# A change to a kernel

A Trainium2 kernel in raw Bass. Each change is traced through the code before it is run; then its result is given, and at the end why.

## The inputs

From the reference program:

~~~python
kernel_name = 'mk_gnn_ffn_d2_gnn_r8_7cca6f'
~~~

The reference program's inputs, by name, type and shape:

~~~text
x: float32 [1250, 1024]
src: int32 [21250]
dst: int32 [21250]
L0_gnn_W1: float32 [1024, 512]
L0_gnn_b1: float32 [512]
L0_gnn_Wg: float32 [4, 1024, 1]
L0_gnn_bg: float32 [4, 1]
L0_ffn_W: float32 [1024, 1024]
L0_ffn_Wp: float32 [256, 1024]
L0_ffn_bp: float32 [256]
L0_ffn_sim: float32 [256, 4]
L0_ffn_temp: float32 [1]
L0_ffn_Wd0: float32 [1, 1024]
L0_ffn_Wu0: float32 [1024, 1]
L0_ffn_Wd1: float32 [2, 1024]
L0_ffn_Wu1: float32 [1024, 2]
L0_ffn_Wd2: float32 [4, 1024]
L0_ffn_Wu2: float32 [1024, 4]
L0_ffn_Wd3: float32 [8, 1024]
L0_ffn_Wu3: float32 [1024, 8]
L1_gnn_W_self0: float32 [1024, 1024]
L1_gnn_W_neigh0: float32 [1024, 1024]
L1_gnn_b0: float32 [1024]
L1_gnn_W_self1: float32 [1024, 1024]
L1_gnn_W_neigh1: float32 [1024, 1024]
L1_gnn_b1: float32 [1024]
L1_ffn_router_w: float32 [8, 1024]
L1_ffn_w1: float32 [8, 1024, 512]
L1_ffn_b1: float32 [8, 512]
L1_ffn_w2: float32 [8, 512, 1024]
L1_ffn_b2: float32 [8, 1024]
~~~

## The kernel

This version passes the check below. Parts that the changes do not touch are left out, as marked.

~~~python
from contextlib import ExitStack, contextmanager
import concourse.bass as bass
from concourse import mybir
from concourse.alu_op_type import AluOpType as ALU
ACT = mybir.ActivationFunctionType
F32, F16, I32 = mybir.dt.float32, mybir.dt.float16, mybir.dt.int32
AX_X = mybir.AxisListType.X
NODES, D = 1250, 1024
NT, TP = 10, 128
NP = NT * TP
CC = 512
assert NP >= NODES + 2
P = 128
# ... lines 14 to 16 left out
EDGES, EP = 21250, 125
NCH = EDGES // EP
assert NCH * EP == EDGES
WIN = 50
NWIN = NODES // WIN
OHR = 2
GC = 5
NGR = NCH // GC
assert NGR * GC == NCH
HALF = 5 * TP
PROJ = 256
RANKS = (1, 2, 4, 8)
NR = sum(RANKS)
NE = 8
CAP = max(1, int(NODES * 2.0 / NE) + 1)
SLOT = -(-CAP // 3)
GS = 1024.0
EPS = 1e-5
SA, SW = 16.0, 256.0
UNSCALE = 1.0 / (SA * SW)
class Steps:
    def __init__(self, eng, sem):
        self.eng, self.sem, self.at, self.local = eng, sem, 0, 0
    def link(self, ins):
        ins.then_inc(self.sem, 1)
        self.at, self.local = self.at + 1, self.local + 1
        self.eng.wait_ge(self.sem, self.at)
    @contextmanager
    def loop(self, start, end, per):
        before, outer = self.at, self.local
        with self.eng.Fori(start, end) as i:
            self.at, self.local = before + (i - start) * per, 0
            yield i
            assert self.local == per, (self.local, per)
        self.at, self.local = before + (end - start) * per, outer + (end - start) * per
def tile_of(t, i):
    if isinstance(i, int):
        return t[:, i]
    v = t[:, bass.ds(i, 1)]
    names = "abc"[: len(v.shape) - 2]
    return v.rearrange(f"p o {' '.join(names)} -> p (o {names[0]}) {' '.join(names[1:])}" if names else "p o -> p o")
STEP = 3
CUTS = 2 ** STEP - 1
BITS = 30
LINKS = 14
PACK = 64
# ... lines 63 to 68 stand in the diff
    with loop(0, NT // 2 - 1, per) as r:
        stats(r + 1), tr(r, 1), ln(r + 1, 0), work(r, 0)
        tr(r + 1, 0), ln(r + 1, 1), work(r, 1)
    tr(NT // 2 - 1, 1), work(NT // 2 - 1, 0), work(NT // 2 - 1, 1)
def staged_late(loop, stats, tr, ln, steps, per=0):
    last = NT // 2 - 1
    def work(i, j, first=False):
        for step, lag in steps:
            if lag == 0:
                step(i, j)
            elif lag == -2:
                if not (isinstance(i, int) and i == last):
                    step(i + 1, j)
            elif not first:
                step(*((i, 0) if j == 1 else (i - 1, 1)))
    stats(0), ln(0, 0), ln(0, 1), tr(0, 0)
    stats(1), tr(0, 1), ln(1, 0), work(0, 0, True)
    with loop(0, last - 1, per) as r:
        tr(r + 1, 0), ln(r + 1, 1), work(r, 1)
        stats(r + 2), tr(r + 1, 1), ln(r + 2, 0), work(r + 1, 0)
    tr(last, 0), ln(last, 1), work(last - 1, 1)
    tr(last, 1), work(last, 0)
    work(last, 1)
    for step, lag in steps:
        if lag == 1:
            step(last, 1)
def chained(loop, steps, per=0, early=None):
    def at(i, j, t=None):
        for step, lag in steps:
            if t is None or 0 <= t - lag < NT:
                step(*((i, j) if lag == 0 else (i - 1, j) if lag == 2 else (i, 0) if j == 1 else (i - 1, 1)))
    at(0, 0, 0), at(0, 1, 1)
    if early:
        early()
    with loop(1, NT // 2, per) as r:
        at(r, 0), at(r, 1)
    at(NT // 2, 0, NT), at(NT // 2, 1, NT + 1)
def flow(loop, load, store, again):
    load(1, 0), load(1, 1), load(2, 0), store(0, 0)
    with loop(0, 2) as r:
        load(r + 2, 1), store(r, 1), again(r + 1, 0)
        load(r + 3, 0), store(r + 1, 0), again(r + 1, 1)
    load(4, 1), store(2, 1), again(3, 0)
    for i in (3, 4):
        store(i, 0), again(i, 1), store(i, 1)
        if i == 3:
# ... lines 115 to 119 left out
        load(r + 3, 1), store(r + 1, 0), again(r + 1, 1)
    store(2, 1), again(3, 0), store(3, 0), again(3, 1), store(3, 1), again(4, 0), ahead()
    store(4, 0), again(4, 1), store(4, 1)
def trailing(loop, work, tr, per=0):
    work(0, 0)
    with loop(0, NT // 2 - 1, per) as r:
        work(r, 1), tr(r, 0)
        work(r + 1, 0), tr(r, 1)
    work(NT // 2 - 1, 1), tr(NT // 2 - 1, 0), tr(NT // 2 - 1, 1)
def over_experts(loop, first, body, last, per=0):
    first()
    with loop(0, 2, per) as r:
        body(r, 0, 2)
        body(r, 1, 2)
    body(2, 0, 2)
    body(2, 1, 1)
    body(3, 0, 0)
    last(3, 1)
def after(i, j):
    return (i, 1) if j == 0 else (i + 1, 0)
def none(*_):
    pass
def build(nc, a):
    with ExitStack() as ctx:
        group = [ctx]
        def sb(name, shape, dt):
            return group[-1].enter_context(nc.sbuf_tensor(name, shape, dt))
        def sem(name):
            return ctx.enter_context(nc.semaphore(name))
        def sem2(name):
            return [sem(f"{name}{j}") for j in range(2)]
        def dram(name, shape, dt):
            return nc.dram_tensor(name, shape, dt).ap()
        x1_d = dram("x1_d", (NP, H), F32)
        xg_d = dram("xg_d", (NP, H), F32)
        out_d = nc.dram_tensor("out", (NP, D), F32, kind="ExternalOutput").ap()
        x2_d = dram("x2_d", (NP, D), F32)
        self_d = dram("self_d", (NP, D), F32)
        h_d = dram("h_d", (NP, 2 * D), F16)
        ps = ctx.enter_context(nc.psum_tensor("ps", [P, 8, 512], F32))
        def bank16(b):
            return ps[:, b, :].bitcast(F16)
        adj = sb("adj", [TP, NT, NP], F16)
        dinv_row = sb("dinv_row", [P, NP], F32)
        ident = sb("ident", [P, P], F32)
# ... lines 165 to 171 stand in the diff
        place = sb("place", [TP, NT, 2, 8], F32)
        tot = sb("tot", [TP, NT, 8], F32)
        posn = sb("posn", [TP, NT, 8], F32)
        sidx = sb("sidx", [SLOT, 2, 3], I32)
        thr = sb("thr", [TP, 5, 8], I32)
        nd = sb("nd", [TP, 3, 8], F32)
        bits = sb("bits", [TP, CUTS, 8], I32)
        low_bit = sb("low_bit", [TP, 8], I32)
        tri16 = sb("tri16", [TP, P], F16)
        tokg = sb("tokg", [TP, NT, 8, 4], F16)
        iota3 = sb("iota3", [TP, 3 * SLOT], F16)
        pads = sb("pads", [SLOT, 3], F32)
        eb1 = sb("eb1", [P, 8, 4], F32)
        lst = sb("lst", [SLOT, 2, 3, 4], F32)
        idx = sb("idx", [SLOT, 2, 3], I32)
        gate = sb("gate", [SLOT, 2, 3], F32)
        sgate = sb("sgate", [SLOT, 2, 3], F32)
        live = sb("live", [TP, 2], F32)
        pidx = sb("pidx", [P, 1], F32)
        bstat = sb("bstat", [TP, 2, 2, 6], F32)
        mv = sb("mv", [TP, 2, 2], F32)
        lnv = sb("lnv", [TP, 5, 2], F32)
        wa = sb("wa", [P, 2, KT, 1024], F16)
        gAL = ctx.enter_context(ExitStack())
        group.append(gAL)
        w1 = wa[:, 0, :, :].rearrange("p (s k) n -> p s (k n)", s=2).rearrange("p s (k n) -> p s k n", n=H)
        w1t = wa[:, 1, :, :].rearrange("p k n -> p (k n)").bitcast(F32).rearrange("p (k n) -> p k n", n=D)
# ... lines 199 to 205 stand in the diff
        bg = sb("bg", [TP, HOPS], F32)
        wg = sb("wg", [P, 4, 8], F32)
        mi = sb("mi", [P, 16], F32)
        gA = ExitStack()
        group.append(gA)
        w1f = sb("w1f", [P, 2, KT // 2, H], F32)
        b1 = sb("b1", [TP, H], F32)
        b1col = sb("b1col", [P, 4], F32)
        bw = sb("bw", [TP, 8], F32)
        v1 = sb("v1", [P, KT, 8], F32)
        v1s = sb("v1s", [P, KT, 16], F16)
        oh_x = sb("oh_x", [P, NGR, GC, P], F16)
        oh_s = oh_x[0:EP]
        xt = oh_x[:].rearrange("p g c n -> p (g c n)")[:, 0:2 * NT * D].bitcast(F32).rearrange("p (t n) -> p t n", n=D)
        dist = sb("dist", [EP, 2, GC, P], F16)
        bstat_a = sb("bstat_a", [TP, NT, 2, 6], F32)
        mv_a = sb("mv_a", [TP, NT, 2], F32)
        lnv_a = sb("lnv_a", [TP, 5, NT], F32)
        y = sb("y", [TP, 2, D], F32)
        yh = sb("yh", [TP, 2, D], F16)
        yl = sb("yl", [TP, 2, D], F16)
        yT = sb("yT", [P, 2, 2, KT, P], F16)
        pt = sb("pt", [TP, 2, 16], F32)
        src_i = sb("src_i", [EP, NCH], I32)
        dst_i = sb("dst_i", [EP, NCH], I32)
        rng_i = sb("rng_i", [NGR, GC * EP], I32)
        rng = w1f[0:NGR, 0].rearrange("p k n -> p (k n)")[:, 0:GC * EP]
        src_f = sb("src_f", [EP, NCH], F32)
        dst_f = sb("dst_f", [EP, NCH], F32)
        shi = sb("shi", [EP, NCH], F32)
        shw = sb("shw", [EP, NCH], F32)
        slo = sb("slo", [EP, NGR, GC], F32)
        code = sb("code", [EP, 2, NGR, GC], F32)
        ctmp = sb("ctmp", [EP, 2, NCH], F32)
        wneg = sb("wneg", [EP, 2], F32)
        io_i = sb("io_i", [P, 512], I32)
        iota128 = sb("iota128", [EP, P], F16)
        iotaw = sb("iotaw", [EP, NT * WIN], F16)
        winlo = sb("winlo", [P, NWIN], F32)
        winneg = sb("winneg", [P, NWIN], F32)
        grid = sb("grid", [P, 1], F32)
        cmm = sb("cmm", [NGR, 2], F32)
        wtmp = sb("wtmp", [NGR, 2, NWIN], F32)
        cand = sb("cand", [NGR, P], F32)
        rmin = sb("rmin", [P, 1], F32)
        rrow = sb("rrow", [1, P], F32)
        lohi_f = sb("lohi_f", [1, 2, NWIN], F32)
        lohi = sb("lohi", [1, NWIN], I32)
        oh_d = sb("oh_d", [EP, OHR, GC, NT * WIN], F16)
        zero16 = sb("zero16", [EP, NT * WIN], F16)
        dcol = sb("dcol", [TP, NT], F32)
        gA.close()
# ... lines 258 to 264 stand in the diff
        acur = sb("acur", [TP, NT], F32)
        bcur = sb("bcur", [TP, NT], F32)
        gp2 = gp[:].rearrange("p a b t n -> p a (b t) n")
        hopd = hop[:].rearrange("p a t h (d n) -> p a t (h d) n", n=P)
        th = sb("th", [TP, 2, HALF], F32)
        hm = sb("hm", [TP, 2, HALF], F32)
        xh = [gp[:, part, HOPS % 2].rearrange("p t n -> p (t n)").bitcast(F32).rearrange("p (t n) -> p t n", n=H)
              for part in range(2)]
        gL.close()
        group.pop()
        gAL.close()
        group.pop()
        gBE = ctx.enter_context(ExitStack())
        group.append(gBE)
        wb = sb("wb", [P, 2, KT, 1024], F16)
        gBC = ExitStack()
        group.append(gBC)
        tb = sb("tb", [P, 2, KT, NT, P], F16)
        cx = sb("cx", [P, 2, D], F32)
        cy = sb("cy", [TP, 1, D], F32)
        cr = sb("cr", [TP, 2, D], F32)
        bias = sb("bias", [TP, D], F32)
        btT = tb[:].rearrange("p a k t n -> p (a k t n)")[:, 0:4 * KT * P].rearrange("p (j a k n) -> p j a k n", j=2, a=2, n=P)
        wpf = tb[:].rearrange("p a k t n -> p (a k t n)")[:, 2 * 4 * KT * P:2 * 4 * KT * P + 2 * KT * (PROJ + NR)].bitcast(
            F32).rearrange("p (k n) -> p k n", k=KT)
        gB = ExitStack()
        group.append(gB)
        byh = sb("byh", [TP, 2, D], F16)
        byl = sb("byl", [TP, 2, D], F16)
        wp = sb("wp", [P, 2, KT, PROJ + NR], F16)
        bp = sb("bp", [TP, PROJ], F32)
        simn = sb("simn", [TP, 4, PROJ], F32)
        junk = sb("junk", [TP, PROJ], F32)
        q = sb("q", [TP, PROJ], F32)
        wu = sb("wu", [48, D], F32)
        wus = sb("wus", [48, D], F16)
        wul = sb("wul", [48, D], F16)
        masku = sb("masku", [48, 4], F32)
        zcat = sb("zcat", [TP, 2, 48], F16)
        zT = sb("zT", [48, P], F16)
        zr = sb("zr", [TP, 2, 16], F32)
        sml = sb("sml", [TP, 48], F32)
        sm4 = sb("sm4", [TP, 8, 4], F32)
        first4 = sb("first4", [TP, 4], F32)
        gB.close()
        group.pop()
# ... lines 311 to 355 left out
        class LN:
            def __init__(self, n, dmas=1, x=0, stats=0, ln=0, turns=0):
                self.dmas = dmas
                self.x0, self.r, self.n, self.m = x, stats, ln, turns
                self.mm, self.out = sem(f"s_{n}_mm"), sem(f"s_{n}_out")
# ... lines 361 to 372 left out
        s_dl, s_dex, s_sc, s_dc, s_rw, s_cm, s_cnt = (sem("s_" + n) for n in ("dl", "dex", "sc", "dc", "rw", "cm", "cnt"))
# ... lines 374 to 376 left out
        s_etr, s_eev, s_f1, s_f2, s_gelu, s_ehi, s_elo = (sem("s_" + n) for n in ("etr", "eev", "f1", "f2", "gelu", "ehi", "elo"))
        s_y, s_yg, s_scat, s_scd, s_wld, s_whi, s_wlo, s_b2 = (
            sem("s_y"), sem("s_yg"), sem("s_scat"), sem("s_scd"), sem2("s_wld"), sem("s_whi"), sem("s_wlo"), sem2("s_b2"))
        s_bc, s_bcc, s_wp, s_wpf, s_wf, s_ws0, s_wn0, s_ws1, s_wn1 = (sem("s_" + n) for n in ("bc", "bcc", "wp", "wpf", "wf", "ws0", "wn0", "ws1", "wn1"))
        s_pj, s_pjf, s_ss, s_nrm, s_lg, s_ex, s_zc, s_zt, s_ztc, s_bout = (
            sem("s_" + n) for n in ("pj", "pjf", "ss", "nrm", "lg", "ex", "zc", "zt", "ztc", "bout"))
# ... lines 383 to 385 left out
        s_edges, s_slo, s_ohs, s_cand, s_candT, s_rmin, s_row, s_lohi = (
            sem("s_" + n) for n in ("edges", "slo", "ohs", "cand", "candT", "rmin", "row", "lohi"))
        s_ohd, s_gfree, s_win, s_winev = sem("s_ohd"), sem("s_gfree"), sem("s_win"), sem("s_winev")
        s_deg, s_degi, s_dct, s_dis0, s_dis = (sem("s_" + n) for n in ("deg", "degi", "dct", "dis0", "dis"))
        s_hopz, s_gp, s_a, s_abc, s_arow = (sem("s_" + n) for n in ("hopz", "gp", "a", "abc", "arow"))
        s_gp0, s_prow, s_cols = sem("s_gp0"), sem("s_prow"), sem("s_cols")
        s_th, s_hm, s_hhi, s_hlo, s_half, s_gev, s_pmm, s_ghi = (
            sem("s_" + n) for n in ("th", "hm", "hhi", "hlo", "half", "gev", "pmm", "ghi"))
# ... lines 394 to 438 left out
        def transposes(pe, L, i, j, hi, lo):
# ... lines 440 to 442 left out
            for part, y_ in enumerate((hi, lo)):
                for k in range(KT):
                    ins = pe.transpose(bank16(part)[:, k * P:k * P + TP], y_[:, k * P:(k + 1) * P],
                                       ident16[0:TP, 0:TP])
            ins.then_inc(L.tr, 1)
        def evacuate(eng, copy, L, i, j, part, dst):
            t = 2 * i + j
            eng.wait_ge(L.tr, L.m + t + 1)
            copy(dst, bank16(part).rearrange("p (k n) -> p k n", n=P)[:, :, 0:TP]).then_inc(L.ev, 1)
        def group_range(eng, regs, w):
            both = eng.value_load(lohi[0:1, bass.ds(w, 1)], min_val=1, max_val=PACK * NGR)
            first, after_last = regs
            eng.reg_mov(first, both // PACK)
            eng.reg_mov(after_last, both % PACK)
            return eng.snap(first, min_val=0, max_val=NGR - 1), eng.snap(after_last, min_val=1, max_val=NGR)
        block = ctx.enter_context(nc.Block())
        @block.gpsimd
        def _(g):
            step = Steps(g, s_pool)
            link = step.link
            g.memset(one32[:], 1.0)
            g.memset(ones16[:], 1.0)
            g.memset(zero16[:], 0.0)
            g.memset(adj[:, :, NODES:NP], 0.0)
            g.memset(yT[:], 0.0)
            link(g.memset(ident[:], 0.0))
            link(g.affine_select(out=ident[:], in_=ident[:], compare_op=ALU.not_equal, fill=1.0, base=0,
                                 pattern=[[-1, P]], channel_multiplier=1))
            link(g.tensor_copy(ident16[:], ident[:]))
            link(g.iota(io_i[0:EP, 0:P], [[1, P]], base=0, channel_multiplier=0))
            link(g.tensor_copy(iota128[:], io_i[0:EP, 0:P]))
            link(g.iota(io_i[0:EP, 0:NT * WIN], [[CW, NT], [1, WIN]], base=1, channel_multiplier=0))
            link(g.tensor_copy(iotaw[:], io_i[0:EP, 0:NT * WIN]))
            link(g.iota(io_i[:, 0:NWIN], [[WIN, NWIN]], base=0, channel_multiplier=0))
            link(g.tensor_copy(winlo[:], io_i[:, 0:NWIN]))
            link(g.tensor_scalar(winneg[:], winlo[:], -1.0, None, ALU.mult))
            link(g.iota(io_i[:, 0:1], [[1, 1]], base=0, channel_multiplier=1))
            link(g.tensor_copy(pidx[:], io_i[:, 0:1]))
            link(g.tensor_copy(grid[:], pidx[:]))
            link(g.iota(io_i[0:TP, 0:NT], [[TP, NT]], base=0, channel_multiplier=1))
            for e in range(NE):
                ins = g.tensor_copy(tokg[:, :, e, 0], io_i[0:TP, 0:NT])
            link(ins)
            for c in range(3):
                link(g.iota(io_i[0:TP, 0:SLOT], [[1, SLOT]], base=c * SLOT + 1, channel_multiplier=0))
                link(g.tensor_copy(iota3[:, c * SLOT:(c + 1) * SLOT], io_i[0:TP, 0:SLOT]))
            g.memset(iota3[:, CAP:3 * SLOT], -5.0)
            link(g.memset(tri16[:], 1.0))
            link(g.affine_select(out=tri16[:], in_=tri16[:], compare_op=ALU.is_gt, fill=0.0, base=0,
                                 pattern=[[1, P]], channel_multiplier=-1))
            link(g.memset(pads[:], 0.0))
            link(g.iota(io_i[0:SLOT, 0:1], [[1, 1]], base=NODES - (CAP - 2 * SLOT), channel_multiplier=1))
            link(g.tensor_copy(pads[:, 2:3], io_i[0:SLOT, 0:1]))
            link(g.affine_select(out=pads[:, 2:3], in_=pads[:, 2:3], compare_op=ALU.is_ge, fill=0.0,
                                 base=-(CAP - 2 * SLOT), pattern=[[1, 1]], channel_multiplier=1))
            link(g.memset(live[:], 1.0))
# ... lines 499 to 505 stand in the diff
                def load(c, j):
                    g.dma_start(stage[:, j, 0:width], src(c)).then_inc(s_stage[j], 16)
                def split(c, j, u):
                    g.wait_ge(s_stage[j], 16 * u)
                    g.sem_inc(s_tick, 1)
                    st = stage[:, j, 0:width]
                    link(g.tensor_scalar(st, st, SW ** 0.5, SW ** 0.5, ALU.mult, ALU.mult))
                    link(g.tensor_copy(hi(c), st))
                    link(g.tensor_tensor(lo(c), st, hi(c), ALU.subtract))
                    g.sem_inc(done, 1)
                u0 = list(uses)
                load(0, 0), load(1, 1)
                with step.loop(0, n // 2 - 1, 6) as r:
                    for j in range(2):
                        split(2 * r + j, j, r + 1 + u0[j])
                        load(2 * r + 2 + j, j)
                for j in range(2):
                    split(n - 2 + j, j, n // 2 + u0[j])
                    uses[j] += n // 2
            def add_x(i, j):
                t = 2 * i + j
                g.wait_ge(A.out, t + 3)
                g.tensor_tensor(tile_of(xt, t)[:, 0:H], tile_of(xt, t)[:, 0:H], tile_of(gn, t), ALU.add).then_inc(s_A_add, 1)
            staged(lambda a_, b_, _: g.Fori(a_, b_), none, none, lambda i, j: ln_low(g, A, i, j, y, yh[:, j, :], yl[:, j, :]),
                   add_x)
            def codes(w, j):
                if not (isinstance(w, int) and w < 2):
                    g.wait_ge(s_win, w - 1)
                    g.sem_inc(s_tick, 1)
                link(g.tensor_copy(wneg[:, j:j + 1], winneg[0:EP, w:w + 1] if isinstance(w, int) else
                                   winneg[0:EP, bass.ds(w, 1)]))
                g.sem_inc(s_tick, 1)
                link(g.tensor_scalar(ctmp[:, j, :], dst_f[:], wneg[:, j:j + 1], -1.0, ALU.add, ALU.max))
                g.sem_inc(s_tick, 1)
                link(g.tensor_scalar(ctmp[:, j, :], ctmp[:, j, :], float(WIN), None, ALU.min))
                g.tensor_tensor(code[:, j].rearrange("p g c -> p (g c)"), ctmp[:, j, :], shw[:], ALU.add).then_inc(s_code, 1)
            g.wait_ge(s_shw, 1)
            codes(0, 0), codes(1, 1)
            with step.loop(1, NWIN // 2, 6) as r:
                codes(2 * r, 0), codes(2 * r + 1, 1)
            codes(NWIN - 1, 0)
            g.wait_ge(s_win, NWIN)
            for j in range(2):
                g.wait_ge(s_A_st[j], 16 * (NT // 2))
            g.sem_inc(s_hopz, 1)
# ... lines 551 to 572 left out
            for part in range(1, 4):
                link(g.tensor_copy(tokg[:, :, :, part], tot[:]))
                if part < 3:
                    link(g.tensor_tensor(tot[:], tot[:], tokg[:, :, :, part], ALU.subtract))
# ... lines 577 to 603 left out
        def _(sp):
# ... lines 605 to 637 left out
            for t, s_ in ((bp[:], a["bp"].partition_broadcast(TP)),
# ... lines 639 to 641 left out
                sp.dma_start(t, s_).then_inc(s_bc, 16)
# ... lines 643 to 743 left out
        def _(pe):
# ... lines 745 to 750 left out
            for k in range(4):
                ins = pe.matmul(ps[0:TP, 7, 0:8], b1col[:, k:k + 1].to_broadcast([P, TP]), wg[:, k, :],
# ... lines 753 to 757 left out
            def products(i, j):
# ... lines 759 to 762 left out
                for k in range(KT):
                    for part, ws in ((0, (0, 1)), (1, (0,))):
                        lhs = yT[:, j, part, k, :]
# ... lines 766 to 768 left out
                        width = 16 if part == 0 else 8
                        ins = pe.matmul(ps[:, 4 + j, 0:width], lhs, v1s[:, k, 0:width], start=(k == 0 and part == 0),
                                        stop=(k == KT - 1), skip_group_check=True)
# ... lines 772 to 775 left out
            pe.transpose(ps[0:P, 6, 0:NGR], cand[:], ident[0:NGR, 0:NGR]).then_inc(s_candT, 1)
            pe.wait_ge(s_rmin, 1)
            pe.matmul(ps[0:1, 7, 0:P], rmin[:, 0:1], ident[:], start=True, stop=True).then_inc(s_row, 1)
# ... lines 779 to 783 left out
            def windows(w0, w1_):
                with pe.Fori(w0, w1_) as w:
# ... lines 786 to 791 left out
                    with pe.Fori(lo, hi) as gr:
                        n = pe.snap(count, min_val=0, max_val=NGR * NWIN)
                        pe.wait_ge(s_ohd, n + 1)
                        for c in range(GC):
                            ins = pe.matmul(acc, tile_of(oh_s[:, :, c, :], gr), tile_of(oh_d[:, :, c, :], n % OHR),
                                            start=False, stop=False, skip_group_check=True)
                        ins.then_inc(s_gfree, 1)
                        pe.reg_add(count, count, 1)
                    pe.matmul(acc, zero16[:, 0:P], zero16[:], start=False, stop=True).then_inc(s_win, 1)
            def degrees(c):
                w_ = min(CC, NP - CC * c)
                for t in range(NT):
                    ins = pe.matmul(ps[:, 4 + c, 0:w_], ones16[0:TP, :], adj[:, t, CC * c:CC * c + w_],
                                    start=(t == 0), stop=(t == NT - 1))
                ins.then_inc(s_deg, 1)
            early = -(-2 * CC // WIN)
            windows(0, early + 2)
            pe.wait_ge(s_winev, early + 2)
            degrees(0), degrees(1)
            windows(early + 2, NWIN)
            pe.wait_ge(s_winev, NWIN + 2)
            degrees(2)
            pe.wait_ge(s_degi, 1)
            for t in range(NT):
                ins = pe.matmul(ps[0:TP, 3, t:t + 1], dinv_row[0:1, t * TP:(t + 1) * TP], one32[:], start=True, stop=True)
            ins.then_inc(s_dct, 1)
            def broadcast_a():
                for t in range(NT):
                    ins = pe.matmul(ps[0:TP, 5 + t // 4, (t % 4) * TP:(t % 4 + 1) * TP],
                                    acur[:, t:t + 1].to_broadcast([TP, TP]), ident[0:TP, 0:TP], start=True, stop=True)
                ins.then_inc(s_a, 1)
            def tile_hop(k, h, g, d, ring):
                if g == 0:
                    pe.wait_ge(s_gev, 10 * k + 5 * h + d + 1)
                for s_ in range(5 * g, 5 * g + 5):
                    wh, wl = (tile_of(hopd[:, part, s_, :, :], 5 * h + d) for part in range(2))
                    gh, gl = (tile_of(gp2[:, part], ring * NT + s_) for part in range(2))
                    acc = ps[:, d, :] if isinstance(d, int) else ps[:, bass.ds(d, 1), :].rearrange("p o n -> p (o n)")
                    pe.matmul(acc, wh, gh, start=(s_ == 0), stop=False, skip_group_check=True)
                    pe.matmul(acc, wh, gl, start=False, stop=False, skip_group_check=True)
                    ins = pe.matmul(acc, wl, gh, start=False, stop=(s_ == NT - 1), skip_group_check=True)
                if g == 1:
                    ins.then_inc(s_half, 1)
            def sources(k, h, g):
                pe.wait_ge(s_hlo, NT * (2 * k + h) + 5 * g + 7)
                pe.wait_ge(s_gp, 2 * k + g + 1)
                pe.sem_inc(s_tick, 1)
            def half_hop(k, h, ring):
                for g in range(2):
                    sources(k, h, g)
# ... lines 842 to 854 stand in the diff
                half_hop(k, 0, k % 2)
                pe.wait_ge(s_hlo, NT * (2 * k + 2) + 2)
                pe.sem_inc(s_tick, 1)
                chain()
# ... lines 859 to 866 stand in the diff
                pe.wait_ge(s_abc, k + 2)
                broadcast_a()
                with pe.Fori(3, 5) as d:
                    tile_hop(k, 1, 0, d, k % 2)
                sources(k, 1, 1)
                with pe.Fori(0, 5) as d:
                    tile_hop(k, 1, 1, d, k % 2)
            half_hop(HOPS - 1, 0, (HOPS - 1) % 2)
            half_hop(HOPS - 1, 1, (HOPS - 1) % 2)
            def wide(lhs, w, b, last=True):
                for k in range(KT):
                    for part, ws in ((0, (0, 1)), (1, (0,))):
                        for w_ in ws:
                            for c in range(2):
                                ins = pe.matmul(ps[:, b + c, :], lhs(part, k), w[:, w_, k, c * 512:(c + 1) * 512],
                                                start=(k == 0 and part == 0 and w_ == 0),
                                                stop=(last and k == KT - 1 and part == 1))
                return ins
            pe.wait_ge(s_wf, KT)
            pe.wait_ge(s_wp, 2)
            def ffn(i, j):
                t = 2 * i + j
                pe.wait_ge(B.ev, 2 * (B.m + t) + 4)
                pe.wait_ge(s_pjf, t + 1)
                n = 0
                for k in range(KT):
                    for part, w_ in ((0, 0), (0, 1), (1, 0)):
                        ins = pe.matmul(ps[:, 6, 0:PROJ + NR], btT[:, j, part, k, :], wp[:, w_, k, :],
                                        start=(n == 0), stop=(n == 3 * KT - 1))
                        n += 1
                ins.then_inc(s_pj, 1)
            def dense(i, j):
                t = 2 * i + j
                pe.wait_ge(B.out, t + 1)
                wide(lambda part, k: btT[:, j, part, k, :], wa, 2 + 2 * j, last=False)
            def turn_down(i, j):
                t = 2 * i + j
                pe.wait_ge(s_zc, t + 1)
                pe.sem_inc(s_tick, 1)
                pe.transpose(bank16(7)[0:48, 0:TP], zcat[:, j], ident16[0:TP, 0:TP]).then_inc(s_zt, 1)
            def up(i, j):
                t = 2 * i + j
                pe.wait_ge(s_bcc, 1)
                pe.wait_ge(s_ztc, t + 1)
                for c in range(2):
                    ins = pe.matmul(ps[:, 2 + 2 * j + c, :], zT[:], wus[:, c * 512:(c + 1) * 512], start=False, stop=True)
# ... lines 913 to 916 left out
            def own(S, w, i, j):
                t = 2 * i + j
                pe.wait_ge(S.out, t + 1)
                wide(lambda part, k: tile_of(tb[:, part, k], t), w, 2 + 2 * j).then_inc(S.mm, 1)
# ... lines 921 to 923 left out
            def means(l):
                for c in range(3):
                    w_ = min(CC, NP - CC * c)
                    with pe.Fori(0, KT // 2) as r:
                        for j in range(2):
                            f = 2 * r + j
                            pe.wait_ge(s_M_m, KT * (3 * l + c) + f + 1)
                            for s_ in range(NT):
                                for part in range(2):
                                    ins = pe.matmul(ps[:, 6 + j, 0:w_], nm[:, part, s_, bass.ds(f * P, P)],
                                                    adj[:, s_, CC * c:CC * c + w_], start=(s_ == 0 and part == 0),
                                                    stop=(s_ == NT - 1 and part == 1))
                            ins.then_inc(s_M_mm, 1)
            def neighbours(l, i, j):
                t = 2 * i + j
                pe.wait_ge(N[l].out, t + 1)
                wide(lambda part, k: tile_of(tb[:, part, k], t), wa, 2 + 2 * j).then_inc(N[l].mm, 1)
# ... lines 941 to 956 left out
            def route(i, j):
# ... lines 958 to 960 left out
                for k in range(KT):
                    pe.matmul(ps[:, 6 + j, 0:16], dyT[:, j, 0, k, :], rws[:, k, :], start=(k == 0), stop=(k == KT - 1),
                              skip_group_check=True)
                    ins = pe.matmul(ps[:, 6 + j, 0:8], dyT[:, j, 1, k, :], rws[:, k, 0:8], start=False, stop=(k == KT - 1),
                                    skip_group_check=True)
# ... lines 966 to 979 left out
            pe.matmul(ps[0:TP, 7, 0:NT * W2], tri16[:, 0:TP], marks_flat, start=True, stop=False, skip_group_check=True)
            for d in range(1, NT):
                pe.matmul(ps[0:TP, 7, d * W2:NT * W2], ones16[0:TP, 0:TP], marks_flat[:, 0:(NT - d) * W2],
                          start=False, stop=False, skip_group_check=True)
            equal = ps[0:TP, 7, 0:NT * W2].rearrange("p (t k n) -> p t k n", k=2, n=NE)[:, :, 1, :]
            for t in range(NT):
                ins = pe.matmul(equal, ones16[0:TP, 0:TP], marks[:, t, 0, :].unsqueeze(1).to_broadcast([TP, NT, NE]),
                                start=False, stop=(t == NT - 1), skip_group_check=True)
# ... lines 988 to 999 left out
            def turn(i, j):
# ... lines 1001 to 1005 left out
                for c in range(3):
                    if c:
                        pe.wait_ge(s_gelu, 4 * e + 2 * c)
                    for part in range(2):
                        for k in range(KT):
                            ins = pe.transpose(bank16(2 * c + part)[:, k * P:k * P + SLOT],
                                               gx[:, j, c, part * D + k * P:part * D + (k + 1) * P], ident16[0:SLOT, 0:SLOT])
                    ins.then_inc(s_etr, 1)
            def ffn1(i, j):
# ... lines 1015 to 1017 left out
                for h in range(4):
                    pe.wait_ge(s_gelu, 4 * e + h + 1)
                    for k in range(KT):
                        for w_, part in ((0, 0), (0, 1), (1, 0)):
                            ins = pe.matmul(ps[:, 2 + h, 0:3 * SLOT], w1b[:, j, w_, k * H + h * P:k * H + (h + 1) * P],
                                            tkT[:, j, part, k, :], start=(k == 0 and w_ == 0 and part == 0),
                                            stop=(k == KT - 1 and w_ == 1))
                    ins.then_inc(s_f1, 1)
            def ffn2(i, j):
# ... lines 1027 to 1029 left out
                for c in range(3):
                    for o in range(2):
                        pe.wait_ge(s_y, 6 * e + 2 * c + o + 1)
                        for h in range(4):
                            for part, w_ in ((0, 0), (0, 1), (1, 0)):
                                ins = pe.matmul(ps[0:SLOT, 6 + o, :], hT[:, part, h, c * SLOT:(c + 1) * SLOT],
                                                w2b[:, j, w_, h * D + o * 512:h * D + (o + 1) * 512],
                                                start=(h == 0 and part == 0 and w_ == 0), stop=(h == 3 and part == 1))
# ... lines 1038 to 1051 left out
        def _(s):
# ... lines 1053 to 1088 left out
            def copy_arow(k):
                s.wait_ge(s_a, k + 1)
                for c in range(3):
                    w_ = min(CC, NP - CC * c)
                    ins = s.activation(arow[:, CC * c:CC * c + w_], ps[0:TP, 5 + c, 0:w_], ACT.Copy)
# ... lines 1094 to 1228 left out
        def _(v):
# ... lines 1230 to 1244 left out
            for c in range(2):
                v.wait_ge(s_w1h, c + 1)
                hi, lo = (w1[:, part, c * KT // 2:(c + 1) * KT // 2, :] for part in range(2))
# ... lines 1248 to 1332 left out
            v.tensor_scalar(dsc[:], dis[:], 1.0 / (2 * SA), None, ALU.mult)
            link(v.tensor_scalar(dis16[:], dis[:], SA, None, ALU.mult))
            v.sem_inc(s_gp0, 1)
            def split_products():
                link(v.tensor_tensor(pnew[:], pcol[:], dis16[:].unsqueeze(2).to_broadcast([TP, NT, 8]), ALU.mult))
                link(v.tensor_copy(pp[:, :, 0:8], pnew[:]))
                link(v.tensor_tensor(pp[:, :, 8:16], pnew[:], pp[:, :, 0:8], ALU.subtract))
            def columns(k):
                v.tensor_copy(acur[:], pcol[:, :, bass.ds(k, 1)].rearrange("p t o -> p (t o)"))
                v.tensor_scalar(bcur[:], pcol[:, :, bass.ds(k + HOPS, 1)].rearrange("p t o -> p (t o)"),
                                bg[:, bass.ds(k, 1)], None, ALU.add).then_inc(s_abc, 1)
            def hop_half(k, h):
                with v.Fori(0, NT // 2) as r:
                    for j in range(2):
                        n = NT * (2 * k + h) + 2 * r + j
                        v.wait_ge(s_th, n + 1)
                        v.wait_ge(s_hhi, n + 1)
                        v.wait_ge(s_hlo, n + 1)
                        v.scalar_tensor_tensor(hm[:, j, :], tile_of(adj[:, :, h * HALF:(h + 1) * HALF], 2 * r + j), 2.0,
                                               th[:, j, :], ALU.mult, ALU.mult).then_inc(s_hm, 1)
                    for j in range(2):
                        n = NT * (2 * k + h) + 2 * r + j
                        v.wait_ge(s_hhi, n + 3)
                        v.tensor_tensor(tile_of(hop[:, 1, :, h, :], 2 * r + j).rearrange("p (d n) -> p d n", n=P)[:, :, 0:TP],
                                        hm[:, j, :].rearrange("p (d n) -> p d n", n=TP),
                                        tile_of(hop[:, 0, :, h, :], 2 * r + j).rearrange("p (d n) -> p d n", n=P)[:, :, 0:TP],
                                        ALU.subtract).then_inc(s_hlo, 1)
            def new_features(k, h, ring, split=True):
                for d in range(5):
                    t = 5 * h + d
                    v.wait_ge(s_half, 10 * k + t + 6)
                    v.scalar_tensor_tensor(gn[:, t, :], ps[0:TP, d, :], dsc[:, t:t + 1], gn[:, t, :],
                                           ALU.mult, ALU.add).then_inc(s_gev, 1)
                    if split:
                        v.wait_ge(s_ghi, 10 * (k + 1) + t + 1)
                        ins = v.scalar_tensor_tensor(tile_of(gp2[:, 1], ring * NT + t), gn[:, t, :], dis16[:, t:t + 1],
                                                     tile_of(gp2[:, 0], ring * NT + t), ALU.mult, ALU.subtract)
                if split:
                    ins.then_inc(s_gp, 1)
            v.sem_inc(s_gev, 5)
            v.sem_inc(s_hm, 2)
            v.sem_inc(s_hhi, 2)
            v.sem_inc(s_hlo, 2)
            columns(0)
            v.wait_ge(s_hopz, 1)
            def first_features(g_):
                for t in range(5 * g_, 5 * g_ + 5):
                    v.wait_ge(s_ghi, t + 1)
                    ins = v.scalar_tensor_tensor(gp2[:, 1, t, :], gn[:, t, :], dis16[:, t:t + 1], gp2[:, 0, t, :],
                                                 ALU.mult, ALU.subtract)
                ins.then_inc(s_gp, 1)
            first_features(0), hop_half(0, 0), first_features(1), split_products()
            link(v.reciprocal(dinv_row[:], dinv_row[:]))
# ... lines 1386 to 1395 stand in the diff
                split_products()
                v.sem_inc(s_tick, 1)
                hop_half(k + 1, 0)
                new_features(k, 1, (k + 1) % 2)
            hop_half(HOPS - 1, 1)
            for h in range(2):
                new_features(HOPS - 1, h, 0, False)
                v.wait_ge(s_xgl[h], 16)
                v.wait_ge(s_gev, 10 * (HOPS - 1) + 5 * h + 10)
                v.tensor_tensor(xh[h], xh[h], gn[:, 5 * h:5 * h + 5, :], ALU.add).then_inc(s_gn, 1)
            v.wait_ge(s_xg[0], 16)
            v.sem_inc(B.out, 2), v.sem_inc(s_pjf, 1)
            def constants():
                v.memset(zT[:], 0.0)
                v.memset(zcat[:], 0.0)
                link(v.memset(wus[:], 0.0))
                v.wait_ge(s_bc, 96)
                NW = 3 * NR
                v.tensor_scalar(masku[:, 2:3], pidx[0:48, :], float(NR), None, ALU.is_ge)
                link(v.tensor_scalar(masku[:, 3:4], pidx[0:48, :], float(2 * NR), None, ALU.is_lt))
                link(v.tensor_tensor(masku[:, 0:1], masku[:, 2:3], masku[:, 3:4], ALU.mult))
                v.tensor_scalar(masku[:, 1:2], masku[:, 0:1], -1.0, 1.0, ALU.mult, ALU.add)
                link(v.tensor_scalar(wu[0:NW, :], wu[0:NW, :], SW, None, ALU.mult))
                link(v.tensor_copy(wus[0:NW, :], wu[0:NW, :]))
                link(v.tensor_tensor(wul[0:NW, :], wu[0:NW, :], wus[0:NW, :], ALU.subtract))
                link(v.tensor_scalar(wul[0:NW, :], wul[0:NW, :], masku[0:NW, 0:1], None, ALU.mult))
                link(v.scalar_tensor_tensor(wus[0:NW, :], wus[0:NW, :], masku[0:NW, 1:2], wul[0:NW, :], ALU.mult, ALU.add))
                v.sem_inc(s_bcc, 1)
                for e in range(4):
                    link(v.tensor_tensor_reduce(junk[:], simn[:, e, :], simn[:, e, :], 1.0, 0.0, ALU.mult, ALU.add, sml[:, e:e + 1]))
                link(v.tensor_scalar(sml[:, 8:9], sml[:, 40:41], LOGIT_MAX, None, ALU.min))
                v.sem_inc(s_ss, 1)
                v.wait_ge(s_nrm, 1)
                link(v.tensor_scalar(sml[:, 4:8], sml[:, 4:8], 1e-12, None, ALU.max))
                link(v.reciprocal(sml[:, 20:24], sml[:, 4:8]))
                link(v.tensor_scalar(sml[:, 24:28], sml[:, 20:24], sml[:, 9:10], None, ALU.mult))
                for e in range(4):
                    ins = v.tensor_scalar(simn[:, e, :], simn[:, e, :], sml[:, 24 + e:25 + e], None, ALU.mult)
                    v.memset(first4[:, e:e + 1], float(4 - e))
                link(ins)
            def low_b(i, j):
                if isinstance(i, int) and (i, j) == (0, 0):
                    v.wait_ge(s_xg[1], 16)
                ln_low(v, B, i, j, cy, byh[:, j, :], byl[:, j, :])
                if isinstance(i, int) and (i, j) == (0, 1):
                    v.wait_ge(s_wp, 1)
                    v.scalar_tensor_tensor(wp[:, 1], wpf, SW, wp[:, 0], ALU.mult, ALU.subtract).then_inc(s_wp, 1)
# ... lines 1443 to 1467 left out
            def gate_b3(i, j):
# ... lines 1469 to 1478 left out
                for e, rank in enumerate(RANKS):
# ... lines 1480 to 1527 left out
            def means(l):
                for c in range(3):
                    nt = min(4, NT - 4 * c)
                    w_ = nt * TP
                    with v.Fori(0, KT // 2) as r:
                        for j in range(2):
# ... lines 1534 to 1537 left out
                            v.tensor_tensor(cx[:, j, 0:w_], ps[:, 6 + j, 0:w_], dinv_row[:, CC * c:CC * c + w_],
                                            ALU.mult).then_inc(s_M_m, 1)
                        for j in range(2):
                            n = KT * (3 * l + c) + 2 * r + j
                            v.wait_ge(s_M_hi, n + 3)
                            v.tensor_tensor(tile_of(tb[:, 1, :, 4 * c:4 * c + nt, :], 2 * r + j)[:, :, 0:TP],
                                            cx[:, j, 0:w_].rearrange("p (t n) -> p t n", n=TP),
# ... lines 1545 to 1615 left out
            def per_expert(x_):
                return x_.unsqueeze(1).to_broadcast([TP, NT, NE])
# ... lines 1618 to 1625 left out
            with step.loop(0, BITS // STEP, 7) as b:
                link(v.tensor_tensor(cuts[:], thr[:, 0, :].unsqueeze(1).to_broadcast([TP, CUTS, NE]), bits[:], ALU.bitwise_or))
                v.tensor_tensor(at_least[:], sc[:].unsqueeze(2).to_broadcast([TP, NT, CUTS, NE]),
                                cuts[:].bitcast(F32).unsqueeze(1).to_broadcast([TP, NT, CUTS, NE]), ALU.is_ge).then_inc(s_cm, 1)
# ... lines 1630 to 1740 left out
~~~

## The check

Each version is built for the chip and then run in the instruction-level simulator with its race detector on. The run must end, and the outputs must be finite and agree with the reference within bounds. A version can fail by a data race, a semaphore race, a deadlock, NaN or inf, wrong values, a read of memory that it has not written, or a refusal by the build. The simulator fills memory that was never written with NaN and refuses most reads of bytes that still belong to an earlier tile.

## Change 1, to the kernel above

~~~diff
--- before.py
+++ after.py
@@ -63,6 +63,7 @@
 CW = WIN + 2
 assert NT * CW < 2048 and NGR < PACK
 BY_DVE = 12
+ROWS = ((0, 3), (3, 2), (5, 3), (8, 2))
 LOGIT_MAX = 4.605170185988092
 def staged(loop, stats, tr, ln, work, per=0):
     stats(0), ln(0, 0), ln(0, 1), tr(0, 0)
@@ -165,7 +166,7 @@
         ident16 = sb("ident16", [P, P], F16)
         ones16 = sb("ones16", [P, P], F16)
         one32 = sb("one32", [1, 1], F32)
-        sel = sb("sel", [16, 8], F32)
+        sel = sb("sel", [P, 8], F32)
         stage = sb("stage", [P, 2, 1024], F32)
         sc = sb("sc", [TP, NT, 8], F32)
         marks = sb("marks", [TP, NT, 2, 8], F16)
@@ -199,7 +200,7 @@
         gn = sb("gn", [TP, NT, H], F32)
         pcol = sb("pcol", [TP, NT, 8], F32)
         pnew = sb("pnew", [TP, NT, 8], F32)
-        pp = sb("pp", [TP, NT, 16], F16)
+        pp = sb("pp", [TP, NT, 32], F16)
         dis = sb("dis", [TP, NT], F32)
         dis16 = sb("dis16", [TP, NT], F32)
         dsc = sb("dsc", [TP, NT], F32)
@@ -258,7 +259,7 @@
         group.pop()
         gL = ExitStack()
         group.append(gL)
-        prow = sb("prow", [16, NT * P], F32)
+        prow = sb("prow", [P, 3 * P], F32)
         hop = sb("hop", [TP, 2, NT, 2, 5 * P], F16)
         gp = sb("gp", [TP, 2, 2, NT, H], F16)
         arow = sb("arow", [TP, NP], F32)
@@ -499,7 +500,11 @@
             link(g.affine_select(out=live[:, 0:1], in_=live[:, 0:1], compare_op=ALU.is_gt, fill=0.0,
                                  base=NODES - (NT - 1) * TP, pattern=[[0, 1]], channel_multiplier=-1))
             link(g.tensor_scalar(live[:, 1:2], live[:, 0:1], 1.0, None, ALU.subtract))
-            link(g.tensor_tensor(sel[:], ident[0:16, 0:8], ident[0:16, 8:16], ALU.add))
+            g.memset(pp[:, :, 16:32], 0.0)
+            link(g.tensor_tensor(sel[:], ident[:, 0:8], ident[:, 8:16], ALU.add))
+            for q in range(1, 4):
+                link(g.tensor_tensor(sel[:], sel[:], ident[:, 32 * q:32 * q + 8], ALU.add))
+                link(g.tensor_tensor(sel[:], sel[:], ident[:, 32 * q + 8:32 * q + 16], ALU.add))
             g.sem_inc(s_const, 1)
             uses = [0, 0]
             def convert(src, n, width, hi, lo, done):
@@ -842,13 +847,14 @@
                     with pe.Fori(0, 5) as d:
                         tile_hop(k, h, g, d, ring)
             def chain():
-                for t0, n in ((0, 4), (4, 1), (5, 3), (8, 2)):
-                    for s_ in range(NT):
-                        for part, w_ in ((0, 16), (1, 8)):
-                            ins = pe.matmul(ps[0:w_, 5 + t0 // 4, (t0 % 4) * P:(t0 % 4 + n) * P], pp[:, s_, 0:w_],
+                for s_ in range(NT):
+                    for part, w_ in ((0, 32), (1, 8)):
+                        for q, (t0, n) in enumerate(ROWS):
+                            ins = pe.matmul(ps[32 * q:32 * q + w_, 5, 0:n * P], pp[:, s_, 0:w_],
                                             hopd[:, part, s_, t0:t0 + n, :], start=(s_ == 0 and part == 0),
-                                            stop=(s_ == NT - 1), skip_group_check=True)
-                ins.then_inc(s_pmm, 1)
+                                            stop=(s_ == NT - 1), skip_group_check=True, tile_position=(0, 32 * q))
+                            if s_ == NT - 1 and part == 1:
+                                ins.then_inc(s_pmm, 1)
             pe.wait_ge(s_abc, 1)
             broadcast_a()
             with pe.Fori(0, HOPS - 1) as k:
@@ -859,8 +865,10 @@
                 sources(k, 1, 0)
                 tile_hop(k, 1, 0, 0, k % 2)
                 pe.wait_ge(s_prow, k + 1)
-                for t in range(NT):
-                    ins = pe.matmul(ps[0:TP, 5, 8 * t:8 * t + 8], prow[:, t * P:t * P + TP], sel[:], start=True, stop=True)
+                for q, (t0, n) in enumerate(ROWS):
+                    for t in range(n):
+                        ins = pe.matmul(ps[0:TP, 6, 8 * (t0 + t):8 * (t0 + t) + 8], prow[32 * q:32 * q + 32, t * P:t * P + TP],
+                                        sel[32 * q:32 * q + 32, :], start=True, stop=True, tile_position=(32 * q, 0))
                 ins.then_inc(s_cols, 1)
                 with pe.Fori(1, 3) as d:
                     tile_hop(k, 1, 0, d, k % 2)
@@ -1386,10 +1394,10 @@
             with step.loop(0, HOPS - 1, 5) as k:
                 hop_half(k, 1)
                 new_features(k, 0, (k + 1) % 2)
-                v.wait_ge(s_pmm, k + 1)
-                v.tensor_copy(prow[:], ps[0:16, 5:8, :].rearrange("p b n -> p (b n)")[:, 0:NT * P]).then_inc(s_prow, 1)
+                v.wait_ge(s_pmm, 4 * k + 4)
+                v.tensor_copy(prow[:], ps[:, 5, 0:3 * P]).then_inc(s_prow, 1)
                 v.wait_ge(s_cols, k + 1)
-                link(v.tensor_tensor(pnew[:], ps[0:TP, 5, 0:8 * NT].rearrange("p (t n) -> p t n", n=8),
+                link(v.tensor_tensor(pnew[:], ps[0:TP, 6, 0:8 * NT].rearrange("p (t n) -> p t n", n=8),
                                      dsc[:].unsqueeze(2).to_broadcast([TP, NT, 8]), ALU.mult))
                 link(v.tensor_tensor(pcol[:], pcol[:], pnew[:], ALU.add))
                 columns(k + 1)
~~~

### Trace

1. The hunks, in order.
 - `ROWS` is added: (0,3), (3,2), (5,3), (8,2).
 - `sel` grows from 16 to 128 partitions.
 - `pp` goes from 16 to 32 fp16 per tile.
 - `prow` changes from [16, 1280] to [128, 384] fp32.
 - Pool zeroes `pp[:, :, 16:32]` and builds `sel` with six more adds.
 - `chain()` puts four column tiles into PSUM bank 5, and `s_pmm` rises by 4 per hop.
 - The column matmuls use row tiles `(32*q, 0)` and write bank 6.
 - DVE waits for `4 * k + 4`, copies bank 5 and reads bank 6.

2. Names and coverage. The lengths 3+2+3+2 sum to 10 = NT, and the starts 0, 3, 5, 8 are contiguous. `hopd` is indexed by (h d), 10 blocks of 128 columns, so `t0:t0 + n` reaches at most 8:10. The widest output is 3 × 128 = 384 fp32, which fits the 512 of one bank. The new loop name `q` is local to the Pool function, to `chain` and to the PE function, so it shadows the buffer `q` there. No printed Pool or PE line uses that buffer; the left-out lines cannot be judged.

3. Does `sel` pick the right rows? Column c gets ones at partitions 32q + c and 32q + 8 + c: q = 0 from `ident[:, 0:8]` plus `ident[:, 8:16]`, and q = 1..3 from the loop. For q = 3 the columns are 96:104 and 104:112, inside 128. Rows 32q+16 to 32q+31 stay 0. Each add is linked before the next, so the in-place sums are ordered.

4. Are the padding columns of `pp` written before PE reads them? `g.memset(pp[:, :, 16:32], 0.0)` has no increment of its own, but the linked add after it completes only when all eight cores have finished their share, and each core takes instructions in order. `s_const` rises after that. PE reads `pp` only after `s_hlo` and `s_abc`, hops later, downstream of the Pool additions that follow `s_const` (`s_A_add`, then `s_hopz`). DVE writes only 0:8 and 8:16. The zeros hold.

5. Accumulation in `chain()`, for q = 1: `start` is true at s_ = 0, part 0, with 32 columns, into partitions 32:64. The Trainium skill's PSUM page confines the clearing to the bank × the quadrants written, so q = 2 cannot wipe q = 1. Part 1 writes 8 rows of the same quadrant, whose bits are set, and adds. Rows 16 to 31 receive 0. Different column tiles may use one bank together. These interleaved groups are legal.

6. Is unwritten PSUM copied by `v.tensor_copy(prow[:], ps[:, 5, 0:3 * P])`? Quadrants 1 and 3 have n = 2, so their columns 256:384 are not in the chain. `broadcast_a` wrote `ps[0:TP, 5, ...]` for t = 0..3, all 512 columns and 128 partitions, before the first chain. Clearing bits leaves data readable, so stale finite numbers are copied. The column loop uses `t < n`, so for q = 1, 3 it stops at column 256. Nothing uses them.

7. Counts. The last part-1 matmul of each q increments: 4 after k = 0, 8 after k = 1, 4k + 4 in general. The wait of 4 cannot be met early. `s_prow` and `s_cols` keep one increment per hop. The DVE loop still holds five links, three in `split_products` and two after it, so `per` = 5 stands.

8. Bank 6 against other engines. Its previous reader is `copy_arow` on ScalarE. The chain waits for `s_hlo`, which needs `s_th`; its ScalarE producer is in left-out lines. The old chain wrote bank 6 at an even earlier point, and the new write comes after `s_prow` too. DVE reads bank 6 after `s_cols`, and the next `broadcast_a` waits for `s_abc`, which follows that read. Cross-engine order on bank 6 is kept.

9. Memory overlay. `prow` falls from 5120 to 1536 bytes, so `hop`, `gp`, `arow`, `acur`, `th` and `hm` shift 3584 bytes down against the older group. `columns(0)` writes `acur` before `s_hopz`; estimated from the printed sizes with H = 512 and KT = 8, it moves from the `io_i` area to the `code`/`ctmp` area. Those bytes were consumed for the windows, and PE's degrees wait for `s_winev`, after which `s_degi` leads to the normalisation and to `columns`. No unordered overlap shows. `pp` adds only 320 bytes.

10. Now the column matmuls. `lhsT` is `prow[32 * q:32 * q + 32, ...]`, K = 32, M = 128; `sel` starts on the same partition, and the tile position matches. Values: each tile gives hi plus lo sums into columns 8(t0 + t), and each one is a single start/stop matmul, so later clears lose no data. With serial execution the numbers are right.

11. Are they serial? The run is q = 0 with t = 0, 1, 2 on row tile 0, then q = 1, t = 0 on row tile 32, and so on, all to `ps[0:TP, 6, ...]`, with no wait between. The TensorE page says matmuls on distinct row groups run concurrently, starting about 4 ns apart. In-order start and end does not separate them. The PSUM page states that different row tiles may not access one bank at the same time, that software must synchronise them, and that two such writes into one bank × quadrant raise a collision, at 4 or more fp32 columns per matmul. Here each has 8 columns over all four quadrants. Three boundaries per hop, q = 0/1, 1/2 and 2/3, have this form.

12. Does any line close it? `ins.then_inc(s_cols, 1)` comes only after all ten. `s_prow` is waited for once, before the first. The columns are disjoint, yet the rule goes by bank and quadrant. Before the change all ten used `prow[:, ...]` of 16 rows at partition 0, one row tile, so the hazard is new. Nothing printed orders it. The four column tiles of step 5 are the permitted case; the row tiles are the forbidden one.

13. Weighing. Values, counts, initialised bytes and overlay close. The remaining fault is the unsynchronised writes of different row tiles to bank 6, first met at k = 0 between q = 0, t = 2 and q = 1, t = 0. It is present in every schedule of the code. Doubt remains whether the detector follows row tiles inside one PE queue; if it took queue order as sufficient, the version would pass. The forecast is a PSUM bank conflict.

Verdict before the run: it fails with a data race (chance of passing: 39 in 100).

### Result

The version failed with a data race.

~~~text
PsumBankConflict: PSUM bank conflict (core 0): PE WRITE(ps) and the earlier PE WRITE(ps) both use PSUM bank 6, partitions 0-31, and nothing orders them: the earlier instruction is PE instruction #1236 and engine PE is only synchronized with PE instructions through #1218. PSUM collision: two Tensor Engine matmuls from different row tiles (stationary operands at SBUF partitions 0 and 32, tiling mode 32x128) write the same PSUM bank quadrant (partitions 0-127 and 0-127) without ordering. The PE array runs different row tiles of one tiling mode concurrently; on trn2 this is NRT error 1004 (PSUM_COLLISION) at 4 or more fp32 columns per matmul and silently wrong sums at 1-2 columns.
Prior Instruction I-2855 :  PE Matmult out=[dt.float32@ps_set+3088:[[4096, 128], [1, 8]]] in=[dt.float32@sel_set:[[8, 32], [1, 8]], dt.float32@prow_set+256:[[384, 32], [1, 128]]] start_tensor_calc=True stop_tensor_calc=True tile_size=(32, 128) tile_position=(0, 0) 
Current Instruction I-2856 :  PE Matmult out=[dt.float32@ps_set+3096:[[4096, 128], [1, 8]]] in=[dt.float32@sel_set+256:[[8, 32], [1, 8]], dt.float32@prow_set+12288:[[384, 32], [1, 128]]] start_tensor_calc=True stop_tensor_calc=True tile_size=(32, 128) tile_position=(32, 0) 
~~~

## Trying a fix

Step 11 found it. #1236 (`I-2855`) is q = 0, t = 2; `I-2856` is q = 1, t = 0. Bytes 3088 and 3096 start columns 16 and 24 of bank 6. Each row tile must finish before the next writes; banks 5 to 7 cannot separate four tiles.

~~~diff
--- before.py
+++ after.py
@@ -867,8 +867,10 @@
                 pe.wait_ge(s_prow, k + 1)
                 for q, (t0, n) in enumerate(ROWS):
+                    if q:
+                        pe.wait_ge(s_cols, 4 * k + q)
                     for t in range(n):
                         ins = pe.matmul(ps[0:TP, 6, 8 * (t0 + t):8 * (t0 + t) + 8], prow[32 * q:32 * q + 32, t * P:t * P + TP],
                                         sel[32 * q:32 * q + 32, :], start=True, stop=True, tile_position=(32 * q, 0))
-                ins.then_inc(s_cols, 1)
+                    ins.then_inc(s_cols, 1)
                 with pe.Fori(1, 3) as d:
                     tile_hop(k, 1, 0, d, k % 2)
@@ -1397,5 +1399,5 @@
                 v.wait_ge(s_pmm, 4 * k + 4)
                 v.tensor_copy(prow[:], ps[:, 5, 0:3 * P]).then_inc(s_prow, 1)
-                v.wait_ge(s_cols, k + 1)
+                v.wait_ge(s_cols, 4 * k + 4)
                 link(v.tensor_tensor(pnew[:], ps[0:TP, 6, 0:8 * NT].rearrange("p (t n) -> p t n", n=8),
                                      dsc[:].unsqueeze(2).to_broadcast([TP, NT, 8]), ALU.mult))
~~~

Each row tile's last matmul raises `s_cols`, and PE waits for `4 * k + q` before the next, so all three boundaries are ordered. DVE waits for all four increments; the next hop's increments follow `s_prow`, hence that wait. The chain and the first copy of bank 5 ran before the reported conflict. Risks are an unseen user of `s_cols` or a later fault in the moved memory; both look smaller than the evidence for passing. Chance of passing: 87 in 100.

The patched version passed the check.

The run confirms that the three waits order the four row tiles in bank 6; the patched version was not run on a chip. The patch cures the fault and keeps the layout, but gives up any overlap between row tiles. "Bytes 3088 and 3096" is false: the offsets count fp32 elements. "Each row tile must finish" is too strong: three banks with one reused after a wait would also satisfy the rule.

## Why change 1 failed

Before the change all ten column matmuls used one row tile at partition 0, so PE's queue order was enough.

The hazard is not confined to the simulator: that page measured error 1004 on trn2 at 4 or more fp32 columns per matmul (this kernel on a chip: not run).

The trace in hindsight. The forecast was right. Steps 11 and 12 decided it, and step 13 named the exact pair. Step 4 is false in "hops later": `chain()` first runs in trip k = 0, right after `half_hop(k, 0, k % 2)`. Its other link holds, since DVE's `v.wait_ge(s_hopz, 1)` precedes that work. Step 7 is false in "two after it": the two links on `pnew` and `pcol` stand before `split_products()` in the loop, though the count of five is right. The result settles step 13's doubt about "whether the detector follows row tiles inside one PE queue": it does. The patched version keeps the column tiles in bank 5 and passes, which supports steps 5 and 6 in the simulator. Step 8 rested partly on left-out ScalarE lines, and step 9's overlay on an estimate that assumed H = 512 and KT = 8.

To carry over. When a change slices a matmul's operands into row tiles, check that matmuls from different row tiles of one tiling mode do not write the same PSUM bank and 32-partition quadrant without a wait for the earlier one's completion or an explicit drain between them; disjoint columns and PE queue order do not protect them.
